# A change to a kernel

A Trainium2 kernel in raw Bass. Each change is traced through the code before it is run; then its result is given, and at the end why.

## The inputs

From the reference program:

~~~python
kernel_name = 'mk_gnn_preln_d4_gnn_r32_dc3f7c'
~~~

The reference program's inputs, by name, type and shape:

~~~text
x: float32 [50000, 96]
src: int32 [50000]
dst: int32 [50000]
edge_attr_32: float32 [50000, 32]
edge_attr_96: float32 [50000, 96]
edge_weight: float32 [50000]
L0_gnn_Wq: float32 [96, 96]
L0_gnn_bq: float32 [96]
L0_gnn_Wk: float32 [96, 96]
L0_gnn_bk: float32 [96]
L0_gnn_We: float32 [96, 96]
L0_gnn_be: float32 [96]
L0_gnn_Wv: float32 [96, 96]
L0_gnn_bv: float32 [96]
L1_gnn_mW1: float32 [128, 96]
L1_gnn_mb1: float32 [96]
L1_gnn_mW2: float32 [96, 96]
L1_gnn_mb2: float32 [96]
L1_gnn_gW1: float32 [128, 96]
L1_gnn_gb1: float32 [96]
L1_gnn_gW2: float32 [96, 1]
L1_gnn_gb2: float32 [1]
L1_gnn_uW1: float32 [192, 96]
L1_gnn_ub1: float32 [96]
L1_gnn_uW2: float32 [96, 96]
L1_gnn_ub2: float32 [96]
L1_gnn_ln_g: float32 [96]
L1_gnn_ln_b: float32 [96]
L3_gnn_W: float32 [96, 96]
L3_gnn_b: float32 [96]
~~~

## The kernel

This version passes the check below. Parts that the changes do not touch are left out, as marked.

~~~python
from contextlib import ExitStack
import concourse.bass as bass
from concourse import mybir
P = 128
N = 50000
D = 96
HEADS = 8
HD = D // HEADS
ED = 32
CH = -(-N // (P * 8)) * 8
J = 8
NB = CH // J
# ... lines 13 to 21 left out
CHS = CH + J
SLOTS = P * CHS
YW = 2 * D + 5
NX = NB + 1
# ... lines 26 to 41 left out
class Own:
    def __init__(self, eng, sem, per_step=0):
        self.eng, self.sem, self.per_step = eng, sem, per_step
        self.first, self.base, self.n = 0, 0, 0
    def loop(self):
        self.first, self.n = self.n, 0
    def step(self, index):
        self.base, self.n = index * self.per_step + self.first, 0
    def add(self, ins):
        ins.then_inc(self.sem, 1)
        self.n += 1
    def settle(self):
        self.eng.wait_ge(self.sem, self.base + self.n)
    def do(self, ins):
        self.add(ins)
        self.settle()
    def end(self):
        assert self.n == self.per_step, (self.n, self.per_step)
# ... lines 60 to 69 left out
def after(eng, sem, count):
    if isinstance(count, int) and count < 1:
        return
    eng.wait_ge(sem, count)
# ... lines 74 to 108 left out
def program(nc, x, src, dst, edge_attr_32, edge_attr_96, edge_weight,
            Wq, bq, Wk, bk, We, be, Wv, bv,
            mW1, mb1, mW2, mb2, gW1, gb1, gW2, gb2, uW1, ub1, uW2, ub2, ln_g, ln_b, W3, b3, out):
    V, A, T, G = nc.vector, nc.scalar, nc.tensor, nc.gpsimd
# ... lines 113 to 135 left out
    with outer:
# ... lines 137 to 140 left out
        s_stream = [Stream([nc.alloc_semaphore(name=f"gathered{k}_{h}") for h in range(K)]) for k in range(3)]
        s_single = nc.alloc_semaphore(name="gathered_single")
        of_pass = []
        def sem(name):
# ... lines 145 to 155 left out
        def sems(name):
            return [sem(f"{name}_{h}") for h in range(2)]
        def quad(name):
            return [sem(f"{name}_{h}") for h in range(K)]
        def cols(t, b):
            return t[:, bass.ds(b * J, J)]
# ... lines 162 to 200 left out
        s_w = sem("weights_loaded")
# ... lines 202 to 231 left out
        iroot = sb("iroot", [P, CHS], F32, nodes)
# ... lines 233 to 235 left out
        def ln_stats(dve, own, b, xin, st, mv, s_mv):
# ... lines 237 to 244 left out
            last.then_inc(s_mv, 1)
        def ln_root(act, b, mv, rn, s_mv, s_sd):
            after(act, s_mv, b + 1)
            A.activation(rn[:, 2, :], mv[:, :, 1], ACT.Sqrt, bias=eps[:]).then_inc(s_sd, 1)
        def ln_scale(dve, own, b, mv, rn, s_sd, s_rn):
            after(dve, s_sd, b + 1)
            own.do(V.reciprocal(rn[:, 0, :], rn[:, 2, :]))
            V.scalar_tensor_tensor(out=rn[:, 1, :], in0=mv[:, :, 0], scalar=-1.0, in1=rn[:, 0, :],
                                   op0=ALU.mult, op1=ALU.mult).then_inc(s_rn, 1)
        def ln_norm(act, b, xin, to, rn, s_rn, func):
            after(act, s_rn, b + 1)
            for j in range(J):
                last = A.activation(to[:, j, :], xin[:, j, :], func, scale=rn[:, 0, j:j + 1], bias=rn[:, 1, j:j + 1])
            return last
        def gather_rows(act, n, h, index, b, s_ix, s_free):
            s_free.wait(act, h, 16 * J * n)
            A.copy(idx_s[:, h, :], cols(index, b)).then_inc(s_ix, 1)
# ... lines 262 to 267 left out
        def scan_step(dve, own, h, w, g, S, slots=2, s_s=None, done=None):
# ... lines 269 to 281 left out
        with ExitStack() as ph:
# ... lines 283 to 311 left out
            s_pad, s_in, s_tail = sem("padding_set"), sem("edges_loaded"), sem("tails_written")
            s_iota, s_zero, s_v, s_diag, s_pf = (sem("iotas"), sem("zeros_set"), sem("graph_vector"),
                                                 sem("diag_ready"), sem("first_broadcast"))
            s_b, s_pc, s_bc = sem("b_and_ends"), sem("carry_summed"), sem("rows_broadcast")
            s_r, s_q = sem("degrees_ready"), sem("degree_roots")
# ... lines 317 to 445 left out
        with ExitStack() as p0:
# ... lines 447 to 451 left out
            mv = sb("n0_mv", [P, K, 2 * J, 2], F32, p0)
            rn = sb("n0_rn", [P, K, 3, 2 * J], F32, p0)
# ... lines 454 to 456 left out
            s_x, s_g, s_st, s_sh, s_sx = (quad("n0_x_in"), s_stream[0], quad("n0_stored"), quad("n0_h_stored"),
                                          quad("n0_own_stored"))
            s_ix, s_mv, s_sd, s_rn, s_h, s_tp, s_tc, s_kf, s_kd, s_one = map(sem, (
                "n0_rows_set", "n0_stats", "n0_root", "n0_scale", "n0_h_ready", "n0_tp_full", "n0_tp_copied",
                "n0_kv_full", "n0_kv_copied", "n0_ones"))
            s_own1, s_own2, s_kz, s_wf, s_wc = map(sem, (
                "n0_vector_stats", "n0_vector_scale", "n0_pointers_zeroed", "n0_weights_full", "n0_weights_copied"))
            with nc.Block() as block:
                @block.sync
                def _(sp):
# ... lines 467 to 478 left out
                    def store_turned(b, n, h):
                        after(sp, s_tc, 2 * b + 2)
                        sp.sem_inc(s_turn_s)
                        sp.dma_start(turned_of(hT_t, b), hT[0:D, h].rearrange("d g e -> d (g e)")
                                     ).then_inc(s_st[h], 16)
                    def store_kv(b, n, h):
                        after(sp, s_kd, 4 * b + 4)
                        sp.sem_inc(s_turn_s)
                        sp.dma_start(rows_of(kv_t, 0, b), kv[:, h]).then_inc(s_st[h], 16)
                    skewed(sp, (1, store_own), (3, store_turned), (2, store_h), (4, store_kv), (-2, load))
                    for h in range(K):
                        sp.wait_ge(s_sx[h], 16 * OF[h])
                        sp.wait_ge(s_sh[h], 32 * OF[h])
                        sp.wait_ge(s_st[h], 32 * OF[h])
# ... lines 493 to 526 left out
                def _(act):
# ... lines 528 to 543 left out
                    def turned(b, n, h):
                        after(act, s_kf, 4 * b - 12)
                        act.wait_ge(s_st[h], 32 * n)
# ... lines 547 to 552 left out
                def _(dve):
# ... lines 554 to 556 left out
                    def stats(b, n, h):
# ... lines 558 to 569 left out
                        last.then_inc(s_mv, 1)
# ... lines 571 to 574 left out
                    def copy(b, n, h):
                        dve.wait_ge(s_st[h], 32 * n)
# ... lines 577 to 581 left out
        with ExitStack() as p0:
# ... lines 583 to 591 left out
            yx = sb("d1_yx", [P, K, J, 2 * D], F32, p0)
            st = sb("d1_st", [P, 2, J, 6], F32, p0)
            mv = sb("d1_mv", [P, K, J, 2], F32, p0)
            rn = sb("d1_rn", [P, K, 3, J], F32, p0)
            mv2 = sb("d1_mv2", [P, K, J, 2], F32, p0)
            rn2 = sb("d1_rn2", [P, K, 3, J], F32, p0)
# ... lines 598 to 602 left out
            s_ea, s_ht, s_h0, s_x, s_se, s_st, s_sc = (
                quad("d1_ea_in"), quad("d1_turned_in"), quad("d1_h0_in"), quad("d1_x_in"),
                quad("d1_e_stored"), quad("d1_stored"), s_stream[0])
            s_te, s_tc, s_eo, s_ee, s_pu, s_ut, s_po, s_hs = map(sems, (
                "d1_te_full", "d1_te_copied", "d1_eo_full", "d1_e_ready", "d1_pu_full", "d1_gelu",
                "d1_po_full", "d1_h_ready"))
            s_sl, s_one, s_mv, s_sd, s_rn, s_ln, s_x2, s_mv2, s_sd2, s_rn2, s_y0 = map(sem, (
                "d1_slots", "d1_ones", "d1_stats", "d1_root", "d1_scale", "d1_ln_ready", "d1_x2_ready", "d1_stats2",
                "d1_root2", "d1_scale2", "d1_y0_ready"))
            s_own1, s_own2, s_own3, s_own4, s_own5 = map(sem, (
                "d1_vector_stats", "d1_vector_scale", "d1_vector_x2", "d1_vector_stats2", "d1_vector_scale2"))
            with nc.Block() as block:
                @block.sync
                def _(sp):
# ... lines 617 to 639 left out
                    def store(b, n, h):
                        after(sp, s_y0, b + 1)
                        sp.sem_inc(s_turn_s)
                        sp.dma_start(rows_of(x2n_t, 0, b), yx[:, h, :, D:2 * D]).then_inc(s_st[h], 16)
                        for t in y_t:
                            sp.dma_start(rows_of(t, 0, b), yx[:, h, :, 0:D]).then_inc(s_st[h], 16)
                    skewed(sp, (6, store_e), (2, load_x), (-2, load), (7, store), (0, load_h0), (-2, load_turned))
                    for h in range(K):
                        sp.wait_ge(s_se[h], 16 * OF[h])
                        sp.wait_ge(s_st[h], 48 * OF[h])
# ... lines 650 to 705 left out
                def _(act):
                    def slots(b, n, h):
                        s_sc.wait(act, h, 16 * J * n)
                        A.copy(idx_s[:, h, :], cols(seg_i, b)).then_inc(s_sl, 1)
                        A.copy(seg_s[:, h], cols(seg, b)).then_inc(s_sl, 1)
# ... lines 711 to 716 left out
                    def gelu(g):
                        def run(b, n, h):
                            after(act, s_po[g], b - 1)
                            after(act, s_pu[g], b + 1)
                            A.activation(uT[0:D, h % 2, g, :], pu[g][0:D, :], ACT.Gelu, bias=c_u1[:]
                                         ).then_inc(s_ut[g], 1)
                        return run
                    def norm(b, n, h):
                        after(act, s_x2, b - 3)
                        ln_norm(act, b, hs[:, h], ln[:, h], rn[:, h], s_rn, ACT.Identity).then_inc(s_ln, 1)
                    def norm2(b, n, h):
                        act.wait_ge(s_st[h], 48 * n)
                        ln_norm(act, b, yx[:, h, :, D:2 * D], yx[:, h, :, 0:D], rn2[:, h], s_rn2, ACT.Relu
                                ).then_inc(s_y0, 1)
# ... lines 731 to 735 left out
                def _(dve):
# ... lines 737 to 744 left out
                    def add(g):
                        def run(b, n, h):
                            c = slice(4 * g, 4 * g + 4)
                            after(dve, s_ln, b - 3)
                            dve.wait_ge(s_h0[h], 16 * (n + 1))
                            after(dve, s_po[g], b + 1)
                            V.tensor_tensor(hs[:, h, c, :], h0[:, h, c, :], po[g][:], ALU.add).then_inc(s_hs[g], 1)
                        return run
                    def stats(b, n, h):
                        after(dve, s_hs[0], b + 1)
                        after(dve, s_hs[1], b + 1)
                        after(dve, s_rn, b - 3)
                        after(dve, s_mv, b)
                        ln_stats(dve, own1, b, hs[:, h], st[:, 0], mv[:, h], s_mv)
                    def scale(b, n, h):
                        after(dve, s_ln, b - 3)
                        own2.step(b)
                        ln_scale(dve, own2, b, mv[:, h], rn[:, h], s_sd, s_rn)
                    def update(b, n, h):
                        own3.step(b)
                        after(dve, s_ln, b + 1)
                        own3.do(V.tensor_tensor(ln[:, h], ln[:, h], r_all[:, 0:1, :].to_broadcast([P, J, D]), ALU.mult))
                        own3.do(V.tensor_tensor(ln[:, h], ln[:, h], r_all[:, 1:2, :].to_broadcast([P, J, D]), ALU.add))
                        own3.end()
                        dve.wait_ge(s_x[h], 48 * (n + 1))
                        dve.wait_ge(s_st[h], 48 * n)
                        V.tensor_tensor(yx[:, h, :, D:2 * D], xs[:, h], ln[:, h], ALU.add).then_inc(s_x2, 1)
                    def stats2(b, n, h):
                        after(dve, s_x2, b + 1)
                        after(dve, s_rn2, b - 3)
                        after(dve, s_mv2, b)
                        ln_stats(dve, own4, b, yx[:, h, :, D:2 * D], st[:, 1], mv2[:, h], s_mv2)
                    def scale2(b, n, h):
                        after(dve, s_y0, b - 3)
                        own5.step(b)
                        ln_scale(dve, own5, b, mv2[:, h], rn2[:, h], s_sd2, s_rn2)
                    skewed(dve, (3, scale), (3, evict(1)), (2, add(0)), (4, scale2), (2, stats), (3, update),
                           (0, evict(0)), (1, add(1)), (3, stats2))
        s_sc.close(OF)
        retire()
        with ExitStack() as p1:
# ... lines 786 to 804 left out
            mv = sb("e0_mv", [P, K, J, 2], F32, p1)
            rn = sb("e0_rn", [P, K, 3, J], F32, p1)
# ... lines 807 to 814 left out
            s_td, s_dc, s_qf, s_qk, s_tp, s_tc, s_uf, s_uc, s_sb, s_su = map(sems, (
                "e0_td_full", "e0_td_copied", "e0_q_full", "e0_q_by_k", "e0_tp_full", "e0_tp_copied", "e0_u_full",
                "e0_u_ready", "e0_xb_stored", "e0_u_stored"))
            s_ix, s_ms, s_pe, s_ke, s_rs, s_sc, s_ex, s_rd, s_s, s_rz, s_ho, s_x1, s_xb, s_mv, s_sd, s_rn, s_h = map(sem, (
# ... lines 819 to 821 left out
            s_own1, s_own2, s_own3, s_own4, s_v, s_cr, s_x0, s_one = map(sem, (
# ... lines 823 to 826 left out
            with nc.Block() as block:
                @block.sync
                def _(sp):
# ... lines 830 to 861 left out
                    skewed(sp, (9, store_u), (5, store_xb), (6, store_h), (4, edges_only(store_sums)),
                           (-1, edges_only(load_e)), (0, edges_only(load_x)), (-1, edges_only(load_hd)), total=NX)
                    for h in range(2):
                        sp.wait_ge(s_sb[h], 16 * (NX // 2))
                        sp.wait_ge(s_su[h], 16 * (NX // 2))
# ... lines 867 to 884 left out
                def _(pe):
# ... lines 886 to 925 left out
                    skewed(pe, (5, turn(0)), (0, edges_only(turn_dst(0))), (6, start_update(1)),
                           (1, edges_only(query(0))), (4, turn(1)), (-1, edges_only(turn_dst(1))),
                           (0, edges_only(query(1))), (5, start_update(0)), (3, edges_only(carry)), total=NX)
                @block.scalar
                def _(act):
                    def slots(b, n, h):
                        gather_rows(act, n, h, src_i, b, s_ix, s_g)
                    def masks(b, n, h):
                        after(act, s_s, b - 3)
                        A.copy(scan_s[:, h], cols(scan, b)).then_inc(s_ms, 1)
                    def keep(b, n, h):
                        s_g.wait(act, h, 16 * J * (n + 1))
                        A.copy(cols(ptr_e, b).unsqueeze(2), gk[:, h, :, 0:1]).then_inc(s_pe, 1)
# ... lines 939 to 951 left out
                    def norm(b, n, h):
# ... lines 953 to 955 left out
                        ln_norm(act, b, x1[:, h], hh[:, h], rn[:, h], s_rn, ACT.Relu).then_inc(s_h, 1)
# ... lines 957 to 968 left out
                    skewed(act, (-2, edges_only(masks)), (4, turned(1)), (1, edges_only(exps)), (6, start_keep(1)),
                           (-4, edges_only(slots)), (0, edges_only(keep)), (3, norm), (4, turned(0)),
                           (-1, edges_only(dst_turned(0))), (-1, edges_only(dst_turned(1))), (5, start_keep(0)),
                           (2, lambda b, n, h: ln_root(act, b, mv[:, h], rn[:, h], s_mv, s_sd)), total=NX)
                @block.vector
                def _(dve):
                    own1, own2, own3, own4, first = (
                        Own(dve, s_own1, J - 1), Own(dve, s_own2, 1), Own(dve, s_own3, 1),
                        Own(dve, s_own4, 1), Own(dve, s_v))
# ... lines 978 to 981 left out
                    def per_head(w):
                        return w.unsqueeze(3).to_broadcast([P, J, HEADS, HD])
# ... lines 984 to 1024 left out
                    def reciprocals(b, n, h):
                        own4.step(b)
                        own4.do(V.tensor_scalar(rz[:], S[:, h, :, D:WZ], 1e-6, None, ALU.add))
                        V.reciprocal(rz[:], rz[:]).then_inc(s_rz, 1)
# ... lines 1029 to 1034 left out
                    def add(b, n, h):
                        dve.wait_ge(s_x[h], 16 * (n + 1))
                        after(dve, s_h, b - 3)
                        after(dve, s_xb, b - 3)
                        V.tensor_tensor(x1[:, h], ho[:], xs[:, h], ALU.add).then_inc(s_x1, 1)
                    def first_sums(b, n, h):
# ... lines 1041 to 1050 left out
                        first.do(V.reciprocal(Z[:, D:WZ], Z[:, D:WZ]))
                        v = Z[:, 0:D].rearrange("p (a d) -> p a d", d=HD)
                        first.do(V.tensor_tensor(v, v, Z[:, D:WZ].unsqueeze(2).to_broadcast([P, HEADS, HD]), ALU.mult))
# ... lines 1054 to 1059 left out
                    def stats(b, n, h):
                        after(dve, s_x1, b + 1)
                        after(dve, s_rn, b - 3)
                        after(dve, s_mv, b)
                        ln_stats(dve, own2, b, x1[:, h], st, mv[:, h], s_mv)
                    def bias(b, n, h):
                        after(dve, s_sb[h % 2], 16 * pairs_before(n, h))
                        V.tensor_tensor(xb[:, h % 2], x1[:, h], r_all[:, 1:2, :].to_broadcast([P, J, D]), ALU.add
                                        ).then_inc(s_xb, 1)
                    def scale(b, n, h):
                        after(dve, s_h, b - 3)
                        own3.step(b)
                        ln_scale(dve, own3, b, mv[:, h], rn[:, h], s_sd, s_rn)
                    skewed(dve, (2, edges_only(messages)), (2, edges_only(sums)), (2, edges_only(reciprocals)),
                           (1, edges_only(keys)), (2, edges_only(normalise)), (1, edges_only(by_query(1))),
                           (1, edges_only(by_query(0))), (3, scale), (1, edges_only(scores)), (1, edges_only(clip)),
                           (2, update), (2, stats), (2, bias), total=NX)
        s_g.close(OF)
        retire()
        with ExitStack() as p3:
# ... lines 1080 to 1093 left out
            yx = sb("e1_yx", [P, K, J, 2 * D], F32, p3)
            st = sb("e1_st", [P, 2, J, 6], F32, p3)
            mv = sb("e1_mv", [P, K, J, 2], F32, p3)
            rn = sb("e1_rn", [P, K, 3, J], F32, p3)
            mv2 = sb("e1_mv2", [P, K, J, 2], F32, p3)
            rn2 = sb("e1_rn2", [P, K, 3, J], F32, p3)
            tp = ps("e1_tp", [P, 4 * P], p3)
            pm = ps("e1_pm", [P, 4 * P], p3)
            pg = ps("e1_pg", [P, 4 * P], p3)
            po = [ps(f"e1_po{g}", [P, 4, D + 1], p3) for g in range(2)]
            pu = ps("e1_pu", [P, 4 * P], p3)
            pv = [ps(f"e1_pv{g}", [P, 4, D], p3) for g in range(2)]
            s_e, s_g, s_ss, s_u, s_h1, s_xb, s_st = (
                quad("e1_ea_in"), s_stream[0], quad("e1_sums_stored"), quad("e1_u0_in"), quad("e1_h1_in"),
                quad("e1_xb_in"), quad("e1_stored"))
            s_po, s_th, s_pd, s_pv, s_hs = map(sems, (
                "e1_po_full", "e1_gate_tanh", "e1_gated", "e1_pv_full", "e1_h_ready"))
# ... lines 1111 to 1120 stand in the diff
            with nc.Block() as block:
                @block.sync
                def _(sp):
                    def load(b, n, h):
                        after(sp, s_tp, 2 * b - 6)
                        load_padded(sp, xe[:, h, :, 0:ED], edge_attr_32, e32_tail, b, s_e[h])
                    def load_u(b, n, h):
                        after(sp, s_pr, b - 1)
                        sp.sem_inc(s_turn_s)
                        sp.dma_start(u0[:, h % 2], slots_of(u0_t, 0, b)).then_inc(s_u[h], 16)
                    def load_h1(b, n, h):
                        after(sp, s_hs[0], b - 1)
                        after(sp, s_hs[1], b - 1)
                        sp.sem_inc(s_turn_s)
                        sp.dma_start(h1[:, h % 2], slots_of(h1_t, ROWS, b)).then_inc(s_h1[h], 16)
                    def load_xb(b, n, h):
                        after(sp, s_x2, b - 1)
# ... lines 1138 to 1143 left out
                    def store(b, n, h):
                        after(sp, s_y0, b + 1)
                        sp.sem_inc(s_turn_s)
                        sp.dma_start(slots_of(x2s_t, 0, b), yx[:, h, :, D:2 * D]).then_inc(s_st[h], 16)
                        sp.dma_start(slots_of(y_t[1], ROWS, b), yx[:, h, :, 0:D]).then_inc(s_st[h], 16)
                    skewed(sp, (6, load_u), (16, store), (0, edges_only(load)), (9, load_h1), (11, load_xb),
                           (7, edges_only(store_sums)), total=NX)
                    for h in range(K):
                        sp.wait_ge(s_st[h], 32 * OFX[h])
# ... lines 1153 to 1168 left out
                def _(pe):
# ... lines 1170 to 1202 left out
                    def turn_gelu(g):
                        def run(b, n, h):
                            after(pe, s_gr, b + 1)
                            after(pe, s_ut, 2 * b + g)
                            for j in range(4):
                                last = T.transpose(pu[0:D, j * P:(j + 1) * P], ur[:, h % 2, 4 * g + j, :], ident[:])
                            last.then_inc(s_ta, 1)
                        return run
                    def outer_layer(g):
                        def run(b, n, h):
                            after(pe, s_ut, 2 * b + 1 + g)
# ... lines 1214 to 1223 left out
                    skewed(pe, (3, hidden_m(0)), (7, turn_gelu(0)), (3, hidden_g(0)), (3, hidden_m(1)),
                           (3, hidden_g(1)), (4, edges_only(message(1))), (2, edges_only(turn(0))),
                           (4, edges_only(message(0))), (2, edges_only(turn(1))), (8, outer_layer(1)),
                           (7, turn_gelu(1)), (8, outer_layer(0)), (6, edges_only(carry)), total=NX)
                @block.scalar
                def _(act):
                    def slots(b, n, h):
                        gather_rows(act, n, h, row_e, b, s_ix, s_g)
                    def masks(b, n, h):
                        after(act, s_s, b - 3)
                        A.copy(scan_s[:, h], cols(scan, b)).then_inc(s_ms, 1)
# ... lines 1235 to 1257 left out
                            A.activation(gate[:, h, 4 * g:4 * g + 4, :], po[g][:, :, D:D + 1], ACT.Tanh,
                                         scale=0.5).then_inc(s_th[g], 1)
                        return edges_only(run)
                    def gelu(b, n, h):
                        after(act, s_pr, b + 1)
                        A.activation(ur[:, h % 2], ur[:, h % 2], ACT.Gelu).then_inc(s_gr, 1)
                    def gelu_turned(g):
                        def run(b, n, h):
                            after(act, s_pv[g], b - 1)
                            after(act, s_ta, 2 * b + 1 + g)
                            A.copy(uT[0:D, h % 2, g, :], pu[0:D, :]).then_inc(s_ut, 1)
                        return run
# ... lines 1270 to 1290 stand in the diff
                            c = slice(4 * g, 4 * g + 4)
                            after(dve, s_s, b - 1)
                            after(dve, s_th[g], b + 1)
                            V.scalar_tensor_tensor(out=g_[:, h % 2, c, :], in0=gate[:, h, c, :].to_broadcast([P, 4, D]),
                                                   scalar=1.0, in1=po[g][:, :, 0:D], op0=ALU.add, op1=ALU.mult
                                                   ).then_inc(s_pd[g], 1)
                        return edges_only(run)
                    def sums(b, n, h):
                        after(dve, s_pd[0], b + 1)
                        after(dve, s_pd[1], b + 1)
                        own.step(b)
                        after(dve, s_ms, b + 1)
                        dve.wait_ge(s_ss[h], 16 * n)
                        after(dve, s_pr, b - 3)
# ... lines 1305 to 1313 left out
                    def first_sums(b, n, h):
# ... lines 1315 to 1317 left out
                        after(dve, s_pr, b - 3)
                        V.tensor_tensor(S[:, h, 0, :], Z[:, 0:D], pm[:, 0:D], ALU.add).then_inc(s_s, 1)
                    def total(b, n, h):
                        (first_sums if isinstance(b, int) and b == NB else sums)(b, n, h)
                    def hidden(b, n, h):
                        after(dve, s_s, b + 1)
                        dve.wait_ge(s_u[h], 16 * (n + 1))
                        after(dve, s_ta, 2 * b - 2)
                        V.tensor_tensor(ur[:, h % 2], S[:, h], u0[:, h % 2], ALU.add).then_inc(s_pr, 1)
                    def add(g):
                        def run(b, n, h):
                            c = slice(4 * g, 4 * g + 4)
                            after(dve, s_ln, b - 1)
                            dve.wait_ge(s_h1[h], 16 * (n + 1))
                            after(dve, s_pv[g], b + 1)
                            V.tensor_tensor(hs[:, h % 2, c, :], h1[:, h % 2, c, :], pv[g][:], ALU.add
                                            ).then_inc(s_hs[g], 1)
                        return run
                    def stats(b, n, h):
                        after(dve, s_hs[0], b + 1)
                        after(dve, s_hs[1], b + 1)
                        after(dve, s_rn, b - 3)
                        after(dve, s_mv, b)
                        ln_stats(dve, own2, b, hs[:, h % 2], st[:, 0], mv[:, h], s_mv)
                    def scale(b, n, h):
                        after(dve, s_ln, b - 3)
                        own3.step(b)
                        ln_scale(dve, own3, b, mv[:, h], rn[:, h], s_sd, s_rn)
                    def update(b, n, h):
                        own4.step(b)
                        after(dve, s_ln, b + 1)
                        v = ln[:, h % 2]
                        own4.do(V.tensor_tensor(v, v, r_all[:, 0:1, :].to_broadcast([P, J, D]), ALU.mult))
                        own4.end()
                        dve.wait_ge(s_xb[h], 16 * (n + 1))
                        dve.wait_ge(s_st[h], 32 * n)
# ... lines 1354 to 1372 stand in the diff
                    first.do(V.tensor_scalar(z0[:], zx[:, 0:D], ALPHA, None, ALU.mult))
        s_g.close(OF)
        retire()
        def wide(t, b, k):
            return cols(t, b)[:, :, k:k + 1].to_broadcast([P, J, D])
        def first_slots(table, first):
            return table[first:first + SLOTS, :].rearrange("(p j) d -> p j d", p=P)[:, CH, :]
        def finish_round(dve, own, s_cr, count, before, s_z, pc):
            own.do(V.tensor_tensor(Z[:, 0:D], F[:, 0:D], before, ALU.add))
            own.add(V.memset(F[:], 0.0))
            dve.wait_ge(s_cr, count)
            own.do(V.tensor_tensor(Z[:, 0:D], Z[:, 0:D], pc[:], ALU.add))
            V.scalar_tensor_tensor(out=zs[:], in0=Z[:, 0:D], scalar=zx[:, 2 * D:2 * D + 1], in1=z0[:], op0=ALU.mult,
                                   op1=ALU.add).then_inc(s_z, 1)
        with ExitStack() as p5:
# ... lines 1388 to 1402 left out
            mv = sb("d3_mv", [P, K, J, 2], F32, p5)
            rn = sb("d3_rn", [P, K, 3, J], F32, p5)
# ... lines 1405 to 1408 left out
            s_g, s_yo, s_cx, s_st, s_xn, s_sz, s_so = (
                s_stream[0], quad("r0_own_in"), quad("r0_start_stored"), quad("r0_stored"), quad("d3_in"),
                quad("d3_z_stored"), quad("d3_out_stored"))
            s_ix, s_ms, s_ck, s_cy, s_cu, s_ss, s_up, s_y, s_own, s_v, s_cr, s_zv, s_zo = map(sem, (
                "r0_rows_set", "r0_masks_set", "r0_start_term", "r0_start_sum", "r0_start_added", "r0_sums", "r0_summed", "r0_values", "r0_vector",
                "r0_vector_first", "r0_carry", "r0_first_values", "r0_first_stored"))
            s_x3, s_xo, s_mv, s_sd, s_rn, s_h, s_tp, s_tc, s_pz, s_z, s_o, s_own1, s_own2 = map(sem, (
                "d3_x3", "d3_x3_biased", "d3_stats", "d3_root", "d3_scale", "d3_h_ready", "d3_tp_full", "d3_tp_copied", "d3_po_full",
                "d3_z_ready", "d3_out_ready", "d3_vector_stats", "d3_vector_scale"))
            s_t = sem("d3_tail_stored")
            out_v = out[0:FULL * CH, :].rearrange("(p j) d -> p j d", j=CH)
            with nc.Block() as block:
                @block.sync
                def _(sp):
# ... lines 1423 to 1435 left out
                    def store_y(b, n, h):
                        after(sp, s_y, b + 1)
                        sp.sem_inc(s_turn_s)
                        sp.dma_start(slots_of(y_t[0], ROWS, b), ys[:, h]).then_inc(s_st[h], 16)
# ... lines 1440 to 1451 left out
                    sp.dma_start(y_t[0][ROWS:ROWS + SLOTS, :].rearrange("(p j) d -> p j d", p=P)[:, CH + 1:CHS, :],
                                 zeros[:, 0:D].unsqueeze(1).to_broadcast([P, J - 1, D])).then_inc(s_zo, 16)
# ... lines 1454 to 1457 left out
                    for h in range(K):
                        sp.wait_ge(s_cx[h], 16 * OF[h])
                        sp.wait_ge(s_st[h], 16 * OF[h])
# ... lines 1461 to 1480 left out
                    def add(b, n, h):
                        after(pe, s_ss, b + 1)
                        for g in range(2):
                            last = T.matmul(pu[h % 2][g][:], ident[:], S[:, h % 2, 4 * g:4 * g + 4, :], start=False, stop=True)
                        last.then_inc(s_up, 1)
# ... lines 1486 to 1504 left out
                def _(act):
                    def slots(b, n, h):
                        gather_rows(act, n, h, row_e, b, s_ix, s_g)
                        after(act, s_ss, b - 3)
                        A.copy(scan_s[:, h], cols(scan, b)).then_inc(s_ms, 1)
                    def begin(b, n, h):
# ... lines 1511 to 1513 left out
                        for j in range(J):
                            last = A.activation(cs[:, h, j, :], yo[:, h, j, :], ACT.Copy, scale=cols(kc_e, b)[:, j, 1:2])
                        last.then_inc(s_ck, 1)
                    def value(b, n, h):
                        act.wait_ge(s_st[h], 16 * n)
                        after(act, s_up, b + 1)
                        for j in range(J):
                            last = A.activation(ys[:, h, j, :], pu[h % 2][j // 4][:, j % 4, :], ACT.Copy,
                                                scale=cols(kc_e, b)[:, j, 0:1])
                        last.then_inc(s_y, 1)
                    def norm(b, n, h):
                        after(act, s_tp, 2 * b - 2)
                        ln_norm(act, b, x3[:, h], h3[:, h % 2], rn[:, h], s_rn, ACT.Relu).then_inc(s_h, 1)
# ... lines 1527 to 1537 left out
                    skewed(act, (-2, slots), (0, copy), (2, value),
                           (-4, lambda b, n, h: ln_root(act, b, mv[:, h], rn[:, h], s_mv, s_sd)),
                           (0, begin), (-3, norm), (-2, turned))
                @block.vector
                def _(dve):
                    own, first = Own(dve, s_own, 2 * J - 1), Own(dve, s_v)
                    own1, own2 = Own(dve, s_own1, 1), Own(dve, s_own2, 1)
# ... lines 1545 to 1553 left out
                    def add(b, n, h):
                        dve.wait_ge(s_xn[h], 32 * (n + 1))
                        after(dve, s_h, b - 3)
                        after(dve, s_xo, b - 3)
                        V.tensor_tensor(x3[:, h], xn[:, h], yn[:, h], ALU.add).then_inc(s_x3, 1)
                        after(dve, s_x3, b + 1)
                        after(dve, s_rn, b - 3)
                        ln_stats(dve, own1, b, x3[:, h], st, mv[:, h], s_mv)
                    def scale(b, n, h):
                        after(dve, s_h, b - 3)
                        own2.step(b)
                        ln_scale(dve, own2, b, mv[:, h], rn[:, h], s_sd, s_rn)
                    def bias(b, n, h):
                        after(dve, s_o, b - 3)
                        V.tensor_tensor(xo[:, h], x3[:, h], r_all[:, 2:3, :].to_broadcast([P, J, D]), ALU.add
# ... lines 1569 to 1583 left out
        with ExitStack() as p6:
# ... lines 1585 to 1591 left out
            s_v, s_ix, s_g, s_up, s_s, s_st, s_ss = (sem("r_vector"), sem("r_rows_set"), s_stream[2],
                                                     sem("r_summed"), sem("r_values"), sem("r_stored"), sem("r_sums"))
            s_c, s_h = sems("r_start_loaded"), quad("r_values_loaded")
            s_end = [sem(f"r_last_gathered_{k}") for k in range(2)]
            s_pu, s_pv = sem("r_last_parts_summed"), sem("r_last_parts_scaled")
            LB = NB - 1
            LEFT = 16 * len(s_end)
            s_cr, s_z, s_zo, s_fv = (sem("r_carry"), sem("r_first_values"), sem("r_first_stored"),
                                     sem("r_vector_first"))
# ... lines 1601 to 1624 left out
            with nc.Block() as block:
                @block.sync
                def _(sp):
                    def one(r, odd):
                        to = y_t[1 - odd]
                        def load(b, n, h):
                            if isinstance(r, int) and r == 0:
                                sp.dma_start(cols(H, b), slots_of(y_t[0], ROWS, b)).then_inc(s_h[h], 16)
# ... lines 1633 to 1635 left out
                        def store(b, n, h):
                            if is_last(b):
                                after(sp, s_pv, r + 1)
                                sp.sem_inc(s_turn_s)
                                sp.dma_start(slots_of(to, ROWS, b)[:, 0:J - 1, :], cols(H, b)[:, 0:J - 1, :]
                                             ).then_inc(s_st, 16)
                                after(sp, s_s, r * NB + b + 1)
                                sp.sem_inc(s_turn_s)
                                sp.dma_start(slots_of(to, ROWS, b)[:, J - 1, :], cols(H, b)[:, J - 1, :]
                                             ).then_inc(s_st, 16)
# ... lines 1646 to 1648 left out
                            sp.dma_start(slots_of(to, ROWS, b), cols(H, b)).then_inc(s_st, 16)
# ... lines 1650 to 1655 left out
                    sp.wait_ge(s_st, 16 * MID * (NB + 1))
                    sp.wait_ge(s_zo, 16 * MID)
                @block.gpsimd
                def _(pool):
                    def one(r, odd):
                        after(pool, s_st, 16 * (NB + 1) * r)
# ... lines 1662 to 1678 left out
                def _(pe):
                    def one(r, odd):
                        def start(b, n, h):
# ... lines 1682 to 1688 left out
                            for to, c in parts:
                                T.matmul(to, ident[:], cols(H, b)[:, c, :], start=True, stop=False)
                                T.matmul(to, ident[:], cs[:, h % 2, c, :], start=False, stop=False)
                        def add(b, n, h):
                            if is_last(b):
                                after(pe, s_v, r * per_round + b * per_batch + 8)
                                T.matmul(pu[h % 2][0][:], ident[:], S[:, h % 2, 0:4, :], start=False, stop=True
                                         ).then_inc(s_pu, 1)
                                after(pe, s_v, r * per_round + b * per_batch + 14)
                                T.matmul(pu[h % 2][1][:, 0:3, :], ident[:], S[:, h % 2, 4:7, :], start=False, stop=True
                                         ).then_inc(s_pu, 1)
                                after(pe, s_ss, r * NB + b + 1)
                                T.matmul(pc[:], B[:], S[:, h % 2, J - 1, :], start=True, stop=True).then_inc(s_cr, 1)
                                T.matmul(p_end[:], ident[:], S[:, h % 2, J - 1, :], start=False, stop=True
                                         ).then_inc(s_up, 1)
                                return
                            after(pe, s_ss, r * NB + b + 1)
                            for g in range(2):
                                last = T.matmul(pu[h % 2][g][:], ident[:], S[:, h % 2, 4 * g:4 * g + 4, :],
                                                start=False, stop=True)
                            last.then_inc(s_up, 1)
# ... lines 1710 to 1713 left out
                def _(act):
                    def one(r, odd):
                        def slots(b, n, h):
                            s_g.wait(act, h, gathered(r, n, h))
                            A.copy(idx_s[:, h, :], cols(row_e, b)).then_inc(s_ix, 1)
                            after(act, s_ss, r * NB + b - 3)
                            A.copy(scan_s[:, h], cols(scan, b)).then_inc(s_ix, 1)
                        def value(b, n, h):
                            if not is_last(b):
                                after(act, s_up, r * NB + b + 1)
                            v, k = cols(H, b), cols(kc_e, b)
# ... lines 1725 to 1766 left out
        with ExitStack() as p7:
# ... lines 1768 to 1778 left out
            mv = sb("l_mv", [P, K, J, 2], F32, p7)
            rn = sb("l_rn", [P, K, 3, J], F32, p7)
# ... lines 1781 to 1786 left out
            s_ld, s_x2, s_sx, s_sz = quad("l_loaded"), quad("l_x2_in"), quad("l_x3_stored"), quad("l_z_stored")
            s_ix, s_ms, s_ss, s_up, s_xv, s_v, s_fv, s_cr, s_zv = map(sem, (
                "l_rows_set", "l_masks_set", "l_sums", "l_summed", "l_values", "l_vector", "l_vector_first",
                "l_carry", "l_first_values"))
            s_x3, s_mv, s_sd, s_rn, s_h, s_tp, s_tc, s_pz, s_z, s_own1, s_own2 = map(sem, (
                "l_x3", "l_stats", "l_root", "l_scale", "l_h_ready", "l_tp_full", "l_tp_copied", "l_po_full",
                "l_z_ready", "l_vector_stats", "l_vector_scale"))
            with nc.Block() as block:
                @block.sync
                def _(sp):
# ... lines 1797 to 1800 left out
                    def load_x2(b, n, h):
                        after(sp, s_x3, b - 3)
                        sp.dma_start(x2[:, h], slots_of(x2s_t, 0, b)).then_inc(s_x2[h], 16)
# ... lines 1804 to 1829 left out
                    def add(b, n, h):
                        after(pe, s_ss, b + 1)
                        for g in range(2):
                            last = T.matmul(pu[h % 2][g][:], ident[:], S[:, h % 2, 4 * g:4 * g + 4, :],
                                            start=False, stop=True)
                        last.then_inc(s_up, 1)
                        if isinstance(b, int) and b == NB - 1:
                            pe.wait_ge(s_xv, NB - 1)
                            T.matmul(pc, B[:], S[:, h % 2, J - 1, :], start=True, stop=True).then_inc(s_cr, 1)
# ... lines 1839 to 1855 left out
                def _(act):
                    def slots(b, n, h):
                        s_g.wait(act, h, 16 * J * n)
                        A.copy(idx_s[:, h, :], cols(row_e, b)).then_inc(s_ix, 1)
                        after(act, s_ss, b - 3)
                        A.copy(scan_s[:, h], cols(scan, b)).then_inc(s_ms, 1)
# ... lines 1862 to 1868 left out
                    def norm(b, n, h):
                        after(act, s_tp, 2 * b - 2)
                        ln_norm(act, b, x3[:, h], h3[:, h % 2], rn[:, h], s_rn, ACT.Relu).then_inc(s_h, 1)
# ... lines 1872 to 1887 left out
                def _(dve):
# ... lines 1889 to 1900 left out
                    def add(b, n, h):
                        dve.wait_ge(s_sx[h], 16 * n)
                        after(dve, s_h, b - 3)
                        if isinstance(b, int) and b == NB:
                            finish_round(dve, first, s_cr, 1, zs[:], s_zv, pc)
                            dve.wait_ge(s_zv, 1)
                            V.scalar_tensor_tensor(out=x3[:, h, 0, :], in0=zs[:], scalar=rz[:], in1=zx[:, D:2 * D],
                                                   op0=ALU.mult, op1=ALU.add).then_inc(s_x3, 1)
                        else:
                            after(dve, s_xv, b + 1)
                            dve.wait_ge(s_x2[h], 16 * (n + 1))
                            V.tensor_tensor(x3[:, h], xv[:, h % 2], x2[:, h], ALU.add).then_inc(s_x3, 1)
                        after(dve, s_x3, b + 1)
                        after(dve, s_rn, b - 3)
                        ln_stats(dve, own1, b, x3[:, h], st[:, h], mv[:, h], s_mv)
# ... lines 1916 to 1922 left out
        with ExitStack() as p8:
# ... lines 1924 to 1931 left out
            s_ix, s_io, s_ms, s_o, s_own, s_v, s_cr = map(sem, (
                "e3_rows_set", "e3_out_rows_set", "e3_masks_set", "e3_out_ready", "e3_vector", "e3_vector_first",
                "e3_carry"))
            with nc.Block() as block:
# ... lines 1936 to 1966 left out
                def _(act):
                    def slots(b, n, h):
                        s_g.wait(act, h, 16 * J * n)
                        A.copy(idx_s[:, h, :], cols(row_e, b)).then_inc(s_ix, 1)
                        after(act, s_o, b - 3)
                        A.copy(scan_s[:, h], cols(scan, b)).then_inc(s_ms, 1)
                    def out_slots(b, n, h):
                        s_d.wait(act, h, 16 * J * n)
                        A.copy(dst_s[:, h, :], cols(out_e, b)).then_inc(s_io, 1)
                    skewed(act, (-2, edges_only(slots)), (1, out_slots), total=NX)
                @block.vector
                def _(dve):
# ... lines 1979 to 1981 left out
                    def finish(b, n, h):
# ... lines 1983 to 2004 left out
                        V.tensor_tensor(v, v, r_all[:, 2:3, :].to_broadcast([P, w, D]), ALU.add).then_inc(s_o, 1)
# ... lines 2006 to 2031 left out
~~~

## The check

Each version is built for the chip and then run in the instruction-level simulator with its race detector on. The run must end, and the outputs must be finite and agree with the reference within bounds. A version can fail by a data race, a semaphore race, a deadlock, NaN or inf, wrong values, a read of memory that it has not written, or a refusal by the build. The simulator fills memory that was never written with NaN and refuses most reads of bytes that still belong to an earlier tile.

## Change 1, to the kernel above

~~~diff
--- before.py
+++ after.py
@@ -1111,10 +1111,9 @@
             s_ix, s_ms, s_s, s_tp, s_tc, s_pm, s_pg, s_mt, s_gt = map(sem, (
                 "e1_rows_set", "e1_masks_set", "e1_sums", "e1_tp_full", "e1_tp_copied", "e1_pm_full", "e1_pg_full",
                 "e1_m_gelu", "e1_g_gelu"))
-            s_pr, s_gr, s_ta, s_ut, s_mv, s_sd, s_rn, s_ln, s_x2, s_mv2, s_sd2, s_rn2, s_sn, s_y0 = map(sem, (
+            s_pr, s_gr, s_ta, s_ut, s_mv, s_sd, s_rn, s_ln, s_x2, s_mv2, s_sd2, s_y0 = map(sem, (
                 "e1_hidden", "e1_hidden_gelu", "e1_gelu_turned", "e1_gelu_copied", "e1_stats",
-                "e1_root", "e1_scale", "e1_ln_ready", "e1_x2_ready", "e1_stats2", "e1_root2", "e1_scale2",
-                "e1_scale2_by_degree", "e1_y0_ready"))
+                "e1_root", "e1_scale", "e1_ln_ready", "e1_x2_ready", "e1_stats2", "e1_root2", "e1_y0_ready"))
             s_own, s_own2, s_own3, s_own4, s_own5, s_own6, s_one, s_cr, s_v = map(sem, (
                 "e1_vector_scan", "e1_vector_stats", "e1_vector_scale", "e1_vector_x2",
                 "e1_vector_stats2", "e1_vector_scale2", "e1_ones", "e1_carry", "e1_vector_first"))
@@ -1270,21 +1269,17 @@
                     def norm(b, n, h):
                         after(act, s_x2, b - 1)
                         ln_norm(act, b, hs[:, h % 2], ln[:, h % 2], rn[:, h], s_rn, ACT.Identity).then_inc(s_ln, 1)
-                    def norm2(b, n, h):
-                        act.wait_ge(s_st[h], 32 * n)
-                        ln_norm(act, b, yx[:, h, :, D:2 * D], yx[:, h, :, 0:D], rn2[:, h], s_sn, ACT.Relu
-                                ).then_inc(s_y0, 1)
                     skewed(act, (5, tanh(1)), (3, gelu_m(0)), (2, edges_only(masks)), (7, gelu_turned(0)),
                            (5, tanh(0)), (3, gelu_g(0)), (10, norm), (3, gelu_g(1)), (3, gelu_m(1)),
                            (-2, edges_only(slots)), (2, edges_only(turned(0))), (6, gelu),
-                           (9, lambda b, n, h: ln_root(act, b, mv[:, h], rn[:, h], s_mv, s_sd)), (13, norm2),
+                           (9, lambda b, n, h: ln_root(act, b, mv[:, h], rn[:, h], s_mv, s_sd)),
                            (11, lambda b, n, h: ln_root(act, b, mv2[:, h], rn2[:, h], s_mv2, s_sd2)),
                            (7, gelu_turned(1)), (2, edges_only(turned(1))), total=NX)
                 @block.vector
                 def _(dve):
                     own, own2, own3, own4, own5, own6, first = (
                         Own(dve, s_own, J - 1), Own(dve, s_own2, 1), Own(dve, s_own3, 1),
-                        Own(dve, s_own4, 1), Own(dve, s_own5, 1), Own(dve, s_own6, 2), Own(dve, s_v))
+                        Own(dve, s_own4, 1), Own(dve, s_own5, 1), Own(dve, s_own6, 3), Own(dve, s_v))
                     first.do(V.memset(S[:], 0.0))
                     def gated(g):
                         def run(b, n, h):
@@ -1354,19 +1349,23 @@
                         V.tensor_tensor(yx[:, h, :, D:2 * D], xb[:, h % 2], v, ALU.add).then_inc(s_x2, 1)
                     def stats2(b, n, h):
                         after(dve, s_x2, b + 1)
-                        after(dve, s_rn2, b - 3)
+                        after(dve, s_y0, b - 3)
                         after(dve, s_mv2, b)
                         ln_stats(dve, own5, b, yx[:, h, :, D:2 * D], st[:, 1], mv2[:, h], s_mv2)
-                    def scale2(b, n, h):
-                        after(dve, s_y0, b - 3)
+                    def norm2(b, n, h):
                         own6.step(b)
-                        ln_scale(dve, own6, b, mv2[:, h], rn2[:, h], s_sd2, s_rn2)
-                        after(dve, s_rn2, b + 1)
-                        own6.add(V.tensor_tensor(rn2[:, h, 0, :], rn2[:, h, 0, :], cols(iroot, b), ALU.mult))
+                        dve.wait_ge(s_st[h], 32 * n)
+                        own6.add(V.tensor_tensor(yx[:, h, :, 0:D], yx[:, h, :, D:2 * D],
+                                                 mv2[:, h, :, 0:1].to_broadcast([P, J, D]), ALU.subtract))
+                        after(dve, s_sd2, b + 1)
+                        own6.do(V.reciprocal(rn2[:, h, 0, :], rn2[:, h, 2, :]))
+                        own6.do(V.tensor_tensor(rn2[:, h, 0, :], rn2[:, h, 0, :], cols(iroot, b), ALU.mult))
                         own6.end()
-                        V.tensor_tensor(rn2[:, h, 1, :], rn2[:, h, 1, :], cols(iroot, b), ALU.mult).then_inc(s_sn, 1)
+                        V.scalar_tensor_tensor(out=yx[:, h, :, 0:D], in0=yx[:, h, :, 0:D], scalar=0.0,
+                                               in1=rn2[:, h, 0, :].unsqueeze(2).to_broadcast([P, J, D]),
+                                               op0=ALU.max, op1=ALU.mult).then_inc(s_y0, 1)
                     skewed(dve, (10, scale), (11, update), (6, hidden), (9, add(1)), (9, add(0)), (9, stats),
-                           (5, gated(1)), (12, scale2), (5, gated(0)), (11, stats2), (5, total), total=NX)
+                           (5, gated(1)), (12, norm2), (5, gated(0)), (11, stats2), (5, total), total=NX)
                     dve.wait_ge(s_y0, NX)
                     first.add(V.tensor_copy(zx[:, 0:2 * D], yx[:, NB % K, 0, :]))
                     first.do(V.tensor_copy(zx[:, 2 * D:YW], kc_e[:, CH, :]))
~~~

### Trace

1. The hunks in order.
 - Semaphores: `s_rn2`, `s_sn` and their two names leave the `e1` map. Twelve targets and twelve names remain.
 - Scalar block: `norm2` and its `(13, norm2)` entry go. `ln_root` on `mv2`, at skew 11, stays.
 - Vector block: `own6` goes from 2 to 3 per step.
 - `stats2`: `after(dve, s_rn2, b - 3)` becomes `after(dve, s_y0, b - 3)`.
 - `scale2` becomes a Vector `norm2`.
 - Vector schedule: `(12, scale2)` becomes `(12, norm2)` in the same list place.

2. Constants. `CH = ceil(50000/1024)*8 = 392`, `NB = 49`, `NX = 50`. Batches run 0 to 49, and the largest Vector skew is 12, so Vector's last round is 61.

3. Names. The target list is `s_pr, s_gr, s_ta, s_ut, s_mv, s_sd, s_rn, s_ln, s_x2, s_mv2, s_sd2, s_y0`. The names end `"e1_stats2", "e1_root2", "e1_y0_ready"`. Each pairs with its own name. The printed users of `s_rn2` and `s_sn` in this phase are all removed; this closes.

4. `own6` count. The subtract is an `add` (n = 1), the reciprocal a `do` (n = 2, waits base + 2), and the multiply a `do` (n = 3, waits base + 3). `end()` finds 3 = 3. At b = 0 the waits are 2 and 3, and at b = 49 they are 149 and 150. The final instruction therefore sees the subtract result and row 0 of `rn2` complete. The step is sound inside.

5. Operands. The subtract has two SBUF inputs, one broadcast over D. The last instruction has an immediate scalar 0.0 and `in1` broadcast over D. Shapes in these two are `[P, 8, 96]` and nothing is in PSUM. All tensors begin at partition 0, so no quadrant mismatch arises. In-place use of `yx[..., 0:D]` is element to same element. These close.

6. Arithmetic. The old result was relu of (x − mean)·r·iroot. The new one is max(x − mean, 0)·(r·iroot). With r positive and iroot an inverse root, the two agree to rounding. Row 1 of `rn2` is no longer written or read by printed lines.

7. Reuse of buffers. `stats2(b)` overwrites `mv2[:, h]` after `s_y0 >= b - 3`, which means `norm2(b-4)` has finished, subtract included. That norm2 also waited `s_sd2 >= b - 3`, so Scalar's read of the old `mv2` has ended. Scalar's new root write to `rn2[:, h, 2]` follows `s_mv2 >= b + 1`, hence the same wait. The subtract's write to `yx[..., 0:D]` follows `dve.wait_ge(s_st[h], 32 * n)`, which covers both stores of the slot's previous use. The store waits `s_y0 >= b + 1`. All close.

8. Deadlock. `norm2(b)` needs `s_sd2 >= b + 1`. That root runs in Scalar's round b + 11, after `s_mv2 >= b + 1` from Vector's round b + 11. Scalar's other waits still have the Vector producers they had. Vector no longer waits for Scalar to issue a norm2, which loosens the pipeline. No cycle appears.

9. First read of `mv2` in `norm2(b)`. Its writer is `stats2(b)` through `ln_stats(dve, own5, ..., mv2[:, h], s_mv2)`. That ends in `last.then_inc(s_mv, 1)`, with no wait following it before the next function begins. Is there a wait on that write before the subtract? The lines ahead of it are `own6.step(b)`, which only sets a base, and the `s_st` wait, which concerns an older store. The `s_sd2` wait comes after the subtract, and it is the first one in `norm2` that would imply `s_mv2 >= b + 1`.

10. Could other Vector waits supply the order? For a middle batch b = 20, `stats2(20)` is in round 31 and `norm2(20)` in round 32. Ahead of `norm2` in round 32 stands `stats(23)`, which waits `s_hs[0] >= 24` and `s_hs[1] >= 24`. Both are incremented by Vector adds issued after `stats2(20)`. The Trainium skill's PSUM page calls this queue strict FIFO, and its Vector page says one intervening Vector operation removed the stale read. The printed code also relies on a later Vector increment covering an earlier write: the old `rn2` row 0 multiply incremented only `s_own6`, yet Scalar waited on `s_sn`. The middle batches are therefore covered incidentally.

11. Drain of the pipeline.
 - b = 47 (round 59): `scale(49)` and `update(48)` stand before `norm2(47)`. The `own4.do` in `update` waits for a Vector instruction issued after `stats2(47)`. Covered.
 - b = 48 (round 60): `update(49)` stands first, again with `own4.do`. Covered.
 - b = 49 (round 61): `scale` would be batch 51, `update` 50, `stats` 52, `hidden` 55 and `total` 56. None exists. Round 60 ended with `stats2(49)`, because `total` there would be batch 55. So the last aggregation into `mv2[:, h]` is directly followed on Vector by `norm2(49)`'s subtract.

12. The remaining wait at b = 49 is `s_st[h] >= 32 * n`. It is met by the stores of the slot's previous use, which depend on an older `s_y0` and nothing in `stats2(49)`. `s_mv2 >= 50` is awaited only by Scalar's root, and Vector meets that result at `after(dve, s_sd2, b + 1)`, after the subtract is issued. The read of `mv2[:, h, :, 0:1]` and the last write of the same bytes are unordered. The Trainium skill's Vector page says the drain between operations does not make a same-engine read after write safe without a semaphore.

13. The previous code met `s_sd2 >= b + 1` before it touched `mv2`, since `ln_scale` starts with `after(dve, s_sd, b + 1)`. Moving the subtract ahead of that wait is what opened the gap. `yx[..., D:2D]` was waited for by `stats2` through `s_x2 >= b + 1`, so that second input is safe.

14. Weighing. Counts, shapes, slot reuse and arithmetic hold. The one fault is the mean read in `norm2`: hidden by neighbouring waits for batches up to 48, and open at batch 49 on every schedule, because it follows from issue order and missing waits. The forecast is that the race detector reports `mv2` written by the last aggregation and read by the subtract. Stale values would be a later consequence.

Verdict before the run: it fails with a data race (chance of passing: 7 in 100).

### Result

The version failed with a data race.

~~~text
RaceCondition: Single-core race (core 0)
READ(e1_mv2) without proper synchronization with prior op WRITE(e1_mv2) which is DVE instruction #8515, but this READ is only synchronized with DVE instructions through #8514.
Prior Instruction I-16471 : DVE BNStatsAggregate out=[dt.float32@e1_mv2_set+16:[[64, 128], [1, 2]]] in=[dt.float32@e1_st_set+48:[[96, 128], [1, 6]]] 
Current Instruction I-16480 : DVE TensorTensor wait:S[e1_stored_1]>=384 out=[dt.float32@e1_yx_set+1536:[[6144, 128], [192, 8], [1, 96]]] in=[dt.float32@e1_yx_set+1632:[[6144, 128], [192, 8], [1, 96]], dt.float32@e1_mv2_set+16:[[64, 128], [2, 8], [0, 96]]] op=AluOpType.subtract  update:S[e1_vector_scale2]++1
~~~

## Trying a fix

Steps 9 to 13 found this: `e1_stored_1` at 384 is 32 * 12 for slot 1, hence batch 49; instruction 8515 is its `stats2` aggregation into `mv2`. The subtract must first wait for `s_mv2 >= b + 1`, which keeps it ahead of the root wait.

~~~diff
--- before.py
+++ after.py
@@ -1355,4 +1355,5 @@
                     def norm2(b, n, h):
                         own6.step(b)
+                        after(dve, s_mv2, b + 1)
                         dve.wait_ge(s_st[h], 32 * n)
                         own6.add(V.tensor_tensor(yx[:, h, :, 0:D], yx[:, h, :, D:2 * D],
~~~

The last aggregation of `stats2(b)` raises `s_mv2` to b + 1, and the wait now precedes the mean read in every batch. No deadlock follows: that increment is issued a round earlier, and `stats2(b + 1)` stands after `norm2(b)`. No count of `s_own6` changes. The report came at batch 49, so little could still be hidden: the `zx` copy and `z0`, guarded by `s_y0`, and later values. Chance of passing: 93 in 100.

The patched version passed the check.

The pass confirms that the wait on `s_mv2` orders the mean read, and that no second fault stood behind the race in the simulator; the patched version was not run on a chip. It cures the fault and adds no more order than the read needs: the subtract still stands ahead of the wait on `s_sd2`. "Hence batch 49" rests on `K` being 4. Its definition stands in left-out lines, but the message bears it out: the row step of `e1_mv2_set` is 64 = `K` * 8 * 2.

## Why change 1 failed

The Trainium skill's VectorE page gives the deciding rule: the drain between two Vector operations does not make a same-engine read after write safe without a semaphore. Before the change, `ln_scale` opened with `after(dve, s_sd, b + 1)`, which implied that `s_mv2` had reached b + 1. Harm on a chip is unclear: likely seven aggregations follow the named write, and the last one's mean is read only late in the subtract.

The trace in hindsight. The forecast was right, by the real cause. Steps 9, 11 and 12 decided it and hold. One detail of the forecast in step 14 is off: it names the last aggregation, while the message names a write at offset 16, which is j = 0 of slot 1; j = 7 would be at offset 30. The run stopped only at batch 49, as step 11 expected, and the patched version passed with the one missing wait added. Steps 9 to 11 rested partly on the left-out body of `skewed` and the left-out lines of `ln_stats`.

To carry over. When an operation is moved ahead of an existing wait on the same engine, check for every input that some wait still ahead of the operation implies that its producer has finished. Trace the last pipeline round too, where neighbouring stages no longer supply incidental waits.
